# A change to a kernel

A Trainium2 kernel in raw Bass. Each change is traced through the code before it is run; then its result is given, and at the end why.

## The inputs

From the reference program:

~~~python
kernel_name = 'mk_adaln_d2_jaxref_r4_1f09a2'
~~~

The reference program's inputs, by name, type and shape:

~~~text
L0_attn_x: float32 [8, 512, 256]
L0_attn_W_ret: float32 [256, 256]
L0_attn_b_ret: float32 [256]
L0_attn_ln1_scale: float32 [256]
L0_attn_ln1_bias: float32 [256]
L0_attn_W1: float32 [256, 1024]
L0_attn_b1: float32 [1024]
L0_attn_W2: float32 [1024, 256]
L0_attn_b2: float32 [256]
L0_attn_ln2_scale: float32 [256]
L0_attn_ln2_bias: float32 [256]
L0_ffn_gate_w: float32 [256, 8]
L0_ffn_w1: float32 [8, 256, 128]
L0_ffn_b1: float32 [8, 128]
L0_ffn_w2: float32 [8, 128, 256]
L0_ffn_b2: float32 [8, 256]
L0_c: float32 [8, 256]
L0_wmod: float32 [256, 1536]
L1_attn_q_w: float32 [256, 256]
L1_attn_q_b: float32 [256]
L1_attn_k_w: float32 [256, 256]
L1_attn_k_b: float32 [256]
L1_attn_v_w: float32 [256, 256]
L1_attn_v_b: float32 [256]
L1_attn_o_w: float32 [256, 256]
L1_attn_o_b: float32 [256]
L1_attn_qn_scale: float32 [256]
L1_attn_kn_scale: float32 [256]
L1_ffn_sg_w: float32 [512, 256]
L1_ffn_su_w: float32 [512, 256]
L1_ffn_sd_w: float32 [256, 512]
L1_ffn_router_w: float32 [8, 256]
L1_ffn_routing_bias: float32 [8]
L1_ffn_wg: float32 [8, 512, 256]
L1_ffn_wu: float32 [8, 512, 256]
L1_ffn_wd: float32 [8, 256, 512]
L1_c: float32 [8, 256]
L1_wmod: float32 [256, 1536]
~~~

## The kernel

This version passes the check below. Parts that the changes do not touch are left out, as marked.

~~~python
from contextlib import ExitStack
import concourse.bass as bass
from concourse import mybir
F32 = mybir.dt.float32
F32R = mybir.dt.float32r
BF16 = mybir.dt.bfloat16
F16 = mybir.dt.float16
ALU = mybir.AluOpType
ACT = mybir.ActivationFunctionType
AX = mybir.AxisListType.X
P = 128
B, S, D = 8, 512, 256
NT = S // P
KC = D // P
F0 = 1024
MC = F0 // P
E = 8
F1 = 512
IC = F1 // P
H, HD = 16, 16
SA, CA, SB, CB = range(4)
MOD_CHUNK = (0, 1, 3, 4)
GA, GB = 2, 5
LN_EPS, RMS_EPS, SUM_EPS = 1e-5, 1e-8, 1e-8
SIG_SCALE = 2.0 ** 14
HEAD, REST = 0, 1
# ... lines 27 to 30 left out
        last = pe.matmul(out, left(i), right(j), start=n == 0, stop=n == len(steps) - 1)
    return last
class Core:
    def __init__(self, nc, ctx):
        self.nc, self.ctx, self.part_sems = nc, ctx, None
        self.x = self.sb("x", [P, B, NT, D])
# ... lines 37 to 43 stand in the diff
        self.neg_half = self.sb("neg_half", [P, B * NT])
        self.gates_dram = nc.dram_tensor("gates", [2, 2, B, D], F32, kind="Internal").ap()
        self.x_first, self.x_rest = self.sem("x_first"), self.sem("x_rest")
        self.constants = self.sem("constants")
        self.start = self.sem("start")
        self.passed = self.sem("passed")
    def sb(self, name, shape, dt=F32, ctx=None):
        return (ctx or self.ctx).enter_context(self.nc.sbuf_tensor(name, shape, dt))
    def sem(self, name):
        sem = self.nc.alloc_semaphore(name)
        if self.part_sems is not None:
            self.part_sems.append(sem)
        return sem
    def begin_part(self):
        self.part_sems = []
    def end_part(self):
        self.nc.clear_and_free_semaphores(self.part_sems)
        self.nc.all_engine_barrier()
# ... lines 62 to 68 stand in the diff
        silu_c = c.sb("silu_c", [P, 2, KC, B], ctx=ctx)
# ... lines 70 to 82 left out
        rows_done, rows_stored = c.sem("rows_done"), c.sem("rows_stored")
        heads_split, rests_split, ones_set = c.sem("heads_split"), c.sem("rests_split"), c.sem("ones_set")
        weights = ((raw_ret, w_ret), (raw_in, w_in), (raw_out, w_out))
        with nc.Block() as block:
            @block.sync
            def _(sp):
                sp.dma_start(cT[:], a["cT"]).then_inc(cond_loaded, 16)
                for l in range(2):
                    sp.dma_start(wmod[:, l], a[f"L{l}_wmod"].rearrange("(k p) n -> p k n", p=P)).then_inc(wmod_loaded, 16)
                x_in = a["L0_attn_x"].rearrange("b (t p) d -> p b t d", p=P)
                sp.dma_start(c.x[:, 0], x_in[:, 0]).then_inc(c.x_first, 16)
# ... lines 94 to 99 stand in the diff
                sp.dma_start(c.gates_dram.rearrange("l k b d -> b l k d"), gate_rows[:]).then_inc(rows_stored, 16)
                sp.wait_ge(rows_stored, 16)
                sp.dma_start(c.gate[:], c.gates_dram[0, 0].unsqueeze(0).broadcast_to([P, B, D])).then_inc(c.constants, 16)
            @block.gpsimd
            def _(pool):
                pool.memset(c.neg_half[:], -0.5).then_inc(c.start, 1)
                pool.memset(ones[:], 1.0).then_inc(ones_set, 1)
                pool.wait_ge(ones_set, 1)
                pool.affine_select(out=c.ident[:], in_=ones[:], compare_op=ALU.is_equal, fill=0.0, base=0,
                                   pattern=[[-1, P]], channel_multiplier=1).then_inc(ones_set, 1)
            @block.scalar
            def _(act):
                act.wait_ge(cond_loaded, 16)
                nc.scalar.activation(silu_c[:], cT[:], ACT.Silu).then_inc(silu_done, 1)
                for n, (raw, split) in enumerate(weights):
                    act.wait_ge(raw_loaded[n], 16)
                    nc.scalar.activation(split[:, HEAD], raw[:], ACT.Copy).then_inc(heads_split, 1)
            @block.tensor
            def _(pe):
                pe.wait_ge(silu_done, 1)
                pe.wait_ge(wmod_loaded, 32)
                for l in range(2):
                    for kind, chunk in enumerate(MOD_CHUNK):
                        for m in range(KC):
                            at = (kind * KC + m) * B
                            col = chunk * D + m * P
                            for k in range(KC):
                                last = nc.tensor.matmul(mod_ps[:, l, at:at + B], wmod[:, l, k, col:col + P],
                                                        silu_c[:, l, k, :], start=k == 0, stop=k == KC - 1)
                    last.then_inc(mod_done, 1)
                    for n, chunk in enumerate((GA, GB)):
                        for k in range(KC):
                            last = nc.tensor.matmul(gate_ps[0:B, l, n * D:(n + 1) * D], silu_c[:, l, k, :],
                                                    wmod[:, l, k, chunk * D:(chunk + 1) * D],
                                                    start=k == 0, stop=k == KC - 1)
# ... lines 135 to 140 stand in the diff
                rows = gate_rows[:].rearrange("b l k d -> b (l k d)")
                nc.vector.tensor_scalar(sign, g, 0.0, 2.0, ALU.is_ge, ALU.mult).then_inc(sign_done, 1)
                dve.wait_ge(sign_done, 1)
                nc.vector.tensor_scalar(sign, sign, -1.0, None, ALU.add).then_inc(sign_done, 1)
                dve.wait_ge(sign_done, 2)
                nc.vector.tensor_tensor(rows, g, sign, ALU.mult).then_inc(size_done, 1)
                dve.wait_ge(size_done, 1)
                nc.vector.scalar_tensor_tensor(out=rows, in0=rows, scalar=0.25, in1=sign, op0=ALU.max,
                                               op1=ALU.mult).then_inc(rows_done, 1)
                dve.wait_ge(mod_done, 2)
                for l in range(2):
                    m = mod_ps[:, l, 0:4 * KC * B].rearrange("p (i k b) -> p i k b", i=4, k=KC)
# ... lines 153 to 162 stand in the diff
        self.stats = c.sb(name + "_stats", [P, NT, 6], ctx=ctx)
        self.moments = c.sb(name + "_moments", [P, NT, 2], ctx=ctx)
        self.eps = eps
        self.shifted = c.sb(name + "_shifted", [P, NT], ctx=ctx)
        self.inv_std = c.sb(name + "_inv_std", [P, NT], ctx=ctx)
        self.stats_done, self.moments_done = c.sem(name + "_stats_done"), c.sem(name + "_moments_done")
        self.shifted_done, self.inv_done = c.sem(name + "_shifted_done"), c.sem(name + "_inv_done")
# ... lines 170 to 179 left out
    def invert(self, pool, b):
        pool.wait_ge(self.moments_done, b + 1)
        self.nc.gpsimd.tensor_tensor(self.shifted[:], self.moments[:, :, 1], self.eps, ALU.add).then_inc(
            self.shifted_done, 1)
        pool.wait_ge(self.shifted_done, b + 1)
        self.nc.gpsimd.tensor_tensor(self.inv_std[:], self.shifted[:], self.c.neg_half[:, 0:NT], ALU.pow).then_inc(
            self.inv_done, 1)
# ... lines 187 to 192 left out
def transposes(pe, c, to, tiles):
    for k in range(KC):
        for t in range(NT):
            last = pe.transpose(to[:, k, t * P:(t + 1) * P], tiles[:, t, k * P:(k + 1) * P], c.ident[:])
# ... lines 197 to 210 stand in the diff
        norm_x, norm_1 = Norm(c, ctx, "norm_x", eps[:]), Norm(c, ctx, "norm_1", eps[:])
        norm_2, norm_next = Norm(c, ctx, "norm_2", eps[:]), Norm(c, ctx, "norm_next", eps[:])
        xn, xn_next = sb("xn", [P, NT, D]), sb("xn_next", [P, NT, D])
        h, h_next = sb("h", [P, KC, S]), sb("h_next", [P, KC, S])
# ... lines 215 to 217 left out
        g = sb("g", [P, G_BUFS, S])
        hidden = sb("hidden", [P, 2, MC, S], F32R)
        gate_scale, gate_bias, y_scaled = sb("gate_scale", [P, D]), sb("gate_bias", [P, D]), sb("y_scaled", [P, NT, D])
        tp_ps = c.psum("tp_ps", 2, ctx)
# ... lines 222 to 228 stand in the diff
        h1_done, h1_split, in_done, g_done = c.sem("h1_done"), c.sem("h1_split"), c.sem("in_done"), c.sem("g_done")
        hidden_split, out_done = c.sem("hidden_split"), c.sem("out_done")
        gate_rows_done, x_biased, scaled_done, x_done = (c.sem("gate_rows_done"), c.sem("x_biased"),
                                                         c.sem("scaled_done"), c.sem("x_done"))
# ... lines 233 to 251 stand in the diff
                pool.memset(half[:], 0.5)
                pool.memset(ident_wide[:].bitcast(F32), 0.0)
                pool.memset(ones[:].bitcast(F32), 1.0)
                pool.memset(b_out_row[:].bitcast(F32), 0.0).then_inc(tables_set, 1)
                pool.wait_ge(tables_set, 1)
                for k in range(KC):
# ... lines 258 to 263 stand in the diff
                    nc.gpsimd.tensor_copy(c.hT[:, :, b, :], h_next[:]).then_inc(hT_kept, 1)
                def rest_h0(b):
                    pool.wait_ge(h0_done, b + 1)
                    nc.gpsimd.tensor_tensor(h0_parts[:, REST], h[:], h0_parts[:, HEAD].bitcast(F32),
                                            ALU.subtract).then_inc(h0_split, 1)
# ... lines 269 to 302 left out
            def _(pe):
# ... lines 304 to 459 left out
            def _(dve):
# ... lines 461 to 571 left out
                update_x(B - 1)
# ... lines 573 to 609 stand in the diff
            if lo < hi:
                nc.vector.tensor_tensor(better[:, :, lo:hi, f], value[:, :, f:f + 1].broadcast_to([P, B * NT, hi - lo]),
                                        value[:, :, lo:hi], op)
    dve.drain()
    nc.vector.tensor_reduce(count, better[:, :, :, :], AX, ALU.add)
    dve.drain()
    nc.vector.tensor_scalar(coef, count, 2.0, None, ALU.is_lt)
    dve.drain()
    nc.vector.tensor_tensor(chosen, coef, value, ALU.mult)
# ... lines 619 to 625 stand in the diff
        peak, total, inv_total = (c.sb("gate_" + n, [P, N], ctx=ctx) for n in ("peak", "total", "inv_total"))
        shifted, power, gates, count, chosen = (c.sb("gate_" + n, [P, N, E], ctx=ctx)
# ... lines 628 to 647 stand in the diff
                dve.wait_ge(power_done, 1)
                nc.vector.tensor_reduce(total[:], power[:], AX, ALU.add)
                dve.drain()
                nc.vector.reciprocal(inv_total[:], total[:])
# ... lines 652 to 660 stand in the diff
            return c.sb("e0_" + name, shape, dt, ctx)
        b_up, b_down, ones, eps = sb("b_up", [P, E]), sb("b_down", [E, D]), sb("ones", [P, 1]), sb("eps", [P, NT])
        norm = Norm(c, ctx, "e0_norm", eps[:])
        h_parts, coef = sb("h_parts", [P, 2, KC, S], F32R), sb("coef", [P, NT, E])
        coefT, acc, y = sb("coefT", [E, S]), sb("acc", [P, NT, D]), sb("y", [P, NT, D])
        g, hidden = sb("g", [P, 2, S]), sb("hidden", [P, 2, 2, S], F32R)
        xn, squares = sb("xn", [P, NT, D]), sb("squares", [P, KC, S])
        tp_ps = c.psum("e0_tp_ps", 2, ctx)
# ... lines 669 to 681 stand in the diff
            def _(pool):
                def take_coef(b):
                    if not (isinstance(b, int) and b == 0):
# ... lines 685 to 698 stand in the diff
                    if e == 0:
                        pe.wait_ge(h_split, b + 1)
                    if e >= 2 or not (isinstance(b, int) and b == 0):
                        pe.wait_ge(g_done, E * b + e - 1)
# ... lines 703 to 705 left out
                def down(b, e):
                    pe.wait_ge(hidden_split, E * b + e + 1)
# ... lines 708 to 762 left out
            def _(act):
# ... lines 764 to 786 left out
                def modulate(b, k):
                    act.wait_ge(c.start, 1)
                    act.wait_ge(xT_done, b + 1)
                    shift, scale = c.mod[:, 1, SA, k, bass.ds(b, 1)], c.mod[:, 1, CA, k, bass.ds(b, 1)]
# ... lines 791 to 814 left out
            def _(dve):
# ... lines 816 to 839 left out
                def update_x(b):
                    dve.wait_ge(c.start, 1)
                    dve.wait_ge(y_done, b + 1)
                    nc.vector.tensor_tensor(c.x[:, b], c.x[:, b], y[:], ALU.add).then_inc(x_done, 1)
                def moments(b):
                    dve.wait_ge(c.start, 1)
                    dve.wait_ge(x_done, b + 1)
                    norm.gather(lambda t: c.x[:, b, t, :])
                    norm.aggregate(dve, b)
                def normalise(b):
                    norm.apply(dve, b, xn, lambda t: c.x[:, b, t, :], xn_done)
# ... lines 851 to 857 stand in the diff
                    for e in range(E):
# ... lines 859 to 866 left out
                dve.wait_ge(c.constants, 32)
# ... lines 868 to 876 left out
def attention_part(c, a, w_qk, w_v, w_o):
# ... lines 878 to 880 left out
    with ExitStack() as ctx:
        def sb(name, shape, dt=F32):
# ... lines 883 to 891 stand in the diff
        qkT = sb("qkT", [P, 2, PAIRS, S], F32R)
# ... lines 893 to 901 left out
        o_parts = sb("o_parts", [P, 2, KC, S], F32R)
        rows, gate_bias = sb("rows", [P, NT, D]), sb("gate_bias", [P, D])
# ... lines 904 to 915 stand in the diff
        N_TABLES = 16 * 6
# ... lines 917 to 920 left out
        with nc.Block() as block:
            @block.sync
            def _(sp):
                for name, to, n in (("qk_bias", qk_bias, 2 * D), ("L1_attn_v_b", v_bias, D), ("L1_attn_o_b", o_bias, D)):
                    sp.dma_start(to[:], a[name].unsqueeze(0).broadcast_to([P, n])).then_inc(tables_loaded, 16)
                sp.dma_start(cos[:], a["cos"]).then_inc(tables_loaded, 16)
                sp.dma_start(sin[:], a["sin"]).then_inc(tables_loaded, 16)
                sp.dma_start(router_w[:], a["router_w"].rearrange("(k p) e -> p k e", p=P)).then_inc(tables_loaded, 16)
                sp.dma_start(c.gate[:], c.gates_dram[1, 0].unsqueeze(0).broadcast_to([P, B, D])).then_inc(c.constants, 16)
            @block.gpsimd
            def _(pool):
# ... lines 932 to 970 left out
                def iteration(b, after):
# ... lines 972 to 984 left out
                    norm.invert(pool, b)
                    if after is not None:
# ... lines 987 to 995 stand in the diff
                for t in range(NT):
# ... lines 997 to 1005 left out
            def _(pe):
# ... lines 1007 to 1130 left out
            def _(act):
# ... lines 1132 to 1166 left out
                def modulate(b):
                    act.wait_ge(c.start, 1)
                    act.wait_ge(xT_done, b + 1)
                    for k in range(KC):
                        last = nc.scalar.activation(h[:, k, :], o_ps[:, k, :], ACT.Identity,
                                                    bias=c.mod[:, 1, SB, k, bass.ds(b, 1)],
                                                    scale=c.mod[:, 1, CB, k, bass.ds(b, 1)])
# ... lines 1174 to 1199 left out
            def _(dve):
                def rest_of_h(b):
                    dve.wait_ge(head_done, b + 1)
                    nc.vector.tensor_tensor(h_parts[:, REST], c.hT[:, :, b, :], h_parts[:, HEAD].bitcast(F32),
                                            ALU.subtract).then_inc(h_split, 1)
                def rotate(b, t):
                    dve.wait_ge(c.start, 1)
# ... lines 1207 to 1213 stand in the diff
                    to = turned[:, buf, :].rearrange("p (h d two) -> p h d two", two=2, d=HD // 2)
# ... lines 1215 to 1230 left out
                def rests(b, t):
                    dve.wait_ge(qk_head_done, NT * b + t + 1)
                    src = rotated[:, t % 2, :].rearrange("p (i h d) -> p i h d", i=2, d=HD)
                    to, of = by_head(t).bitcast(F32R), by_head(t)
# ... lines 1235 to 1245 left out
                def sum_parts(b, pair):
# ... lines 1247 to 1256 left out
                    to = rows[:, :, 2 * pair * HD:(2 * pair + 2) * HD].rearrange("p t (n d) -> p n t d", n=2)
# ... lines 1258 to 1300 left out
                def iteration(b, after):
# ... lines 1302 to 1328 left out
                    normalise(b)
# ... lines 1330 to 1338 stand in the diff
                keep_values(0, 0)
# ... lines 1340 to 1343 left out
                    rests(0, t)
# ... lines 1345 to 1380 stand in the diff
    CHUNK = (2 * KC * F1 + IC * D) // B
    with ExitStack() as ctx:
        def sb(name, shape, dt=F32):
# ... lines 1384 to 1390 stand in the diff
        down_ps = c.psum("e1_down_ps", NT, ctx)
        (raw_loaded, w_head_done, w_split, h_head_done, h_split, gate_done, up_done, silu_done, gu_done, hidden_head_done,
         hidden_split, down_done, acc_done, y_done, x_done, stored) = (
# ... lines 1394 to 1399 stand in the diff
            at = (2 * k + which) * F1 + i * P
            return weights(buf, part)[:, at:at + P]
        def down_rows(buf, part, i):
            at = 2 * KC * F1 + i * D
            return weights(buf, part)[:, at:at + D]
# ... lines 1405 to 1411 stand in the diff
                view = out.rearrange("b (t p) d -> b p t d", p=P)
                with sp.Fori(0, B) as b:
# ... lines 1414 to 1419 stand in the diff
                    pe.wait_ge(w_split, chunks)
                    pe.wait_ge(h_split, n + 1)
# ... lines 1422 to 1428 left out
                    pe.wait_ge(acc_done, n + 1)
# ... lines 1430 to 1444 left out
            def _(act):
# ... lines 1446 to 1449 left out
                def step(n, b, buf, after, more_weights):
                    def silu_of(i):
                        act.wait_ge(gate_done, IC * n + i + 1)
                        nc.scalar.activation(silu[:, i % 2, :], gate_ps[:, i % 2, :], ACT.Silu).then_inc(silu_done, 1)
                    silu_of(0)
                    act.wait_ge(acc_done, n + 1)
                    for i in range(IC):
# ... lines 1457 to 1459 left out
                        nc.scalar.activation(hidden[:, HEAD, i, :], gu[:, i % 2, :], ACT.Copy).then_inc(hidden_head_done, 1)
                    if after is not None:
                        act.wait_ge(up_done, IC * (n + 1))
# ... lines 1463 to 1468 stand in the diff
                head_of_h(0)
                with act.Fori(0, E // 2) as q:
# ... lines 1471 to 1479 left out
            def _(dve):
# ... lines 1481 to 1488 left out
                def step(n, b, buf, after, more_weights):
# ... lines 1490 to 1509 left out
                    dve.wait_ge(down_done, n + 1)
# ... lines 1511 to 1514 left out
                    last.then_inc(acc_done, 1)
                def finish(b):
                    dve.wait_ge(acc_done, b + E * B + 2)
                    nc.vector.tensor_tensor(acc[:, b], acc[:, b], c.gate[:, b, :].unsqueeze(1).broadcast_to([P, NT, D]),
# ... lines 1519 to 1529 stand in the diff
                dve.wait_ge(c.constants, 64)
                with dve.Fori(0, E // 2) as q:
# ... lines 1532 to 1540 left out
def program(nc, a, out):
    with ExitStack() as ctx:
        c = Core(nc, ctx)
        with ExitStack() as weights:
# ... lines 1545 to 1572 stand in the diff
    return np.ascontiguousarray(v.reshape(-1, P).T)
def layout(i):
    import numpy as np
    o = {"cT": np.ascontiguousarray(np.stack([i[f"L{l}_c"].T.reshape(KC, P, B).transpose(1, 0, 2) for l in range(2)], 1))}
    for name, of in (("b_ret", "L0_attn_b_ret"), ("ln1_scale", "L0_attn_ln1_scale"), ("ln1_bias", "L0_attn_ln1_bias"),
                     ("b_in", "L0_attn_b1"), ("e0_b_up", "L0_ffn_b1"), ("qn_scale", "L1_attn_qn_scale"),
                     ("kn_scale", "L1_attn_kn_scale")):
# ... lines 1580 to 1584 left out
    for name, of in (("wqT", "L1_attn_q_w"), ("wkT", "L1_attn_k_w"), ("wvT", "L1_attn_v_w"), ("woT", "L1_attn_o_w"),
                     ("router_w", "L1_ffn_router_w")):
# ... lines 1587 to 1589 left out
    experts = []
    for gate, up, down in [tuple(i["L1_ffn_" + n] for n in ("sg_w", "su_w", "sd_w"))] + [
            tuple(i["L1_ffn_" + n][e] for n in ("wg", "wu", "wd")) for e in range(E)]:
# ... lines 1593 to 1615 left out
~~~

## The check

Each version is built for the chip and then run in the instruction-level simulator with its race detector on. The run must end, and the outputs must be finite and agree with the reference within bounds. A version can fail by a data race, a semaphore race, a deadlock, NaN or inf, wrong values, a read of memory that it has not written, or a refusal by the build. The simulator fills memory that was never written with NaN and refuses most reads of bytes that still belong to an earlier tile.

## Change 1, to the kernel above

~~~diff
--- before.py
+++ after.py
@@ -37,7 +37,8 @@
         self.hT = self.sb("hT", [P, KC, B, S])
         self.logits = self.sb("logits", [P, B, NT, E])
         self.coef = self.sb("coef", [P, B, NT, E])
-        self.square_sum = self.sb("square_sum", [P, B, NT])
+        self.mean_square = self.sb("mean_square", [P, B, NT])
+        self.inv_rms = self.sb("inv_rms", [P, B, NT])
         self.mod = self.sb("mod", [P, 2, 4, KC, B])
         self.gate = self.sb("gate", [P, B, D])
         self.ident = self.sb("ident", [P, P])
@@ -62,7 +63,7 @@
         self.part_sems = None
     def psum(self, name, n, ctx):
         return ctx.enter_context(self.nc.psum_tensor(name, [P, n, 512], F32))
-def modulation_and_weights(c, a, w_ret, w_in, w_out):
+def modulation_and_weights(c, a, tables, w_ret, w_in, w_out):
     nc = c.nc
     with ExitStack() as ctx:
         cT = c.sb("cT", [P, 2, KC, B], ctx=ctx)
@@ -94,6 +95,7 @@
                 sp.dma_start(raw_ret[:], a["L0_attn_W_ret"].rearrange("(k p) n -> p k n", p=P)).then_inc(raw_loaded[0], 16)
                 sp.dma_start(raw_in[:], a["L0_attn_W1"].rearrange("(k p) n -> p k n", p=P)).then_inc(raw_loaded[1], 16)
                 sp.dma_start(raw_out[:], a["L0_attn_W2"].rearrange("(k p) n -> p k n", p=P)).then_inc(raw_loaded[2], 16)
+                tables.load(sp, a)
                 for b in range(1, B):
                     sp.dma_start(c.x[:, b], x_in[:, b]).then_inc(c.x_rest, 16)
                 sp.wait_ge(rows_done, 1)
@@ -135,6 +137,10 @@
                     last.then_inc(gates_done, 1)
             @block.vector
             def _(dve):
+                for n, (raw, split) in enumerate(weights):
+                    dve.wait_ge(heads_split, n + 1)
+                    nc.vector.tensor_tensor(split[:, REST], raw[:], split[:, HEAD].bitcast(F32),
+                                            ALU.subtract).then_inc(rests_split, 1)
                 dve.wait_ge(gates_done, 2)
                 g = gate_ps[0:B, :, :].rearrange("b l n -> b (l n)")
                 sign = gate_sign[:].rearrange("b l k d -> b (l k d)")
@@ -153,10 +159,21 @@
                     for i in range(4):
                         nc.vector.tensor_scalar(c.mod[:, l, i], m[:, i], 1.0 if i in (CA, CB) else 0.0, None,
                                                 ALU.add).then_inc(mod_scales, 1)
-                for n, (raw, split) in enumerate(weights):
-                    dve.wait_ge(heads_split, n + 1)
-                    nc.vector.tensor_tensor(split[:, REST], raw[:], split[:, HEAD].bitcast(F32),
-                                            ALU.subtract).then_inc(rests_split, 1)
+class RetentionTables:
+    def __init__(self, c, ctx):
+        self.b_ret, self.ln1_scale, self.ln1_bias = (c.sb(n, [P, KC], ctx=ctx) for n in ("b_ret", "ln1_scale", "ln1_bias"))
+        self.b_in, self.gate_w = c.sb("b_in", [P, MC], ctx=ctx), c.sb("gate_w", [P, KC, E], ctx=ctx)
+        self.ln2_scale, self.ln2_bias = c.sb("ln2_scale", [P, D], ctx=ctx), c.sb("ln2_bias", [P, D], ctx=ctx)
+        self.b_out = c.sb("b_out", [1, D], ctx=ctx)
+        self.loaded = c.sem("tables_loaded")
+        self.LOADS = 8
+    def load(self, sp, a):
+        for name in ("b_ret", "ln1_scale", "ln1_bias", "b_in"):
+            sp.dma_start(vars(self)[name][:], a[name]).then_inc(self.loaded, 16)
+        for name in ("ln2_scale", "ln2_bias"):
+            sp.dma_start(vars(self)[name][:], a["L0_attn_" + name].unsqueeze(0).broadcast_to([P, D])).then_inc(self.loaded, 16)
+        sp.dma_start(self.b_out[:], a["L0_attn_b2"].unsqueeze(0)).then_inc(self.loaded, 16)
+        sp.dma_start(self.gate_w[:], a["L0_ffn_gate_w"].rearrange("(k p) e -> p k e", p=P)).then_inc(self.loaded, 16)
 class Norm:
     def __init__(self, c, ctx, name, eps):
         self.c, self.nc = c, c.nc
@@ -197,14 +214,14 @@
     return last
 def rows_of(ps, t):
     return ps[:, t // 2, (t % 2) * D:(t % 2 + 1) * D]
-def retention_part(c, a, w_ret, w_in, w_out):
+def retention_part(c, tables, w_ret, w_in, w_out):
     nc = c.nc
     with ExitStack() as ctx:
         def sb(name, shape, dt=F32):
             return c.sb(name, shape, dt, ctx)
-        b_ret, ln1_scale, ln1_bias = sb("b_ret", [P, KC]), sb("ln1_scale", [P, KC]), sb("ln1_bias", [P, KC])
-        b_in, gate_w = sb("b_in", [P, MC]), sb("gate_w", [P, KC, E])
-        ln2_scale, ln2_bias, b_out = sb("ln2_scale", [P, D]), sb("ln2_bias", [P, D]), sb("b_out", [1, D])
+        b_ret, ln1_scale, ln1_bias, b_in, gate_w = (tables.b_ret, tables.ln1_scale, tables.ln1_bias, tables.b_in,
+                                                    tables.gate_w)
+        ln2_scale, ln2_bias, b_out = tables.ln2_scale, tables.ln2_bias, tables.b_out
         half, eps = sb("half", [P, S]), sb("ln_eps", [P, NT])
         ident_wide = sb("ident_wide", [P, KC, D], F32R)
         ones, b_out_row = sb("ones", [P, P], F32R), sb("b_out_row", [P, D], F32R)
@@ -222,7 +239,7 @@
         ret_ps = c.psum("ret_ps", 2, ctx)
         in_ps = c.psum("in_ps", 2, ctx)
         out_ps = c.psum("out_ps", 2, ctx)
-        tables_loaded, tables_set, b_out_head = c.sem("tables_loaded"), c.sem("tables_set"), c.sem("b_out_head")
+        tables_loaded, tables_set, b_out_head = tables.loaded, c.sem("tables_set"), c.sem("b_out_head")
         xn_done, xT_done, h0_done, h0_split = c.sem("xn_done"), c.sem("xT_done"), c.sem("h0_done"), c.sem("h0_split")
         ret_done, sig_done, average_done = c.sem("ret_done"), c.sem("sig_done"), c.sem("average_done")
         sum_done, sumT_done, n1_done, n1T_done = c.sem("sum_done"), c.sem("sumT_done"), c.sem("n1_done"), c.sem("n1T_done")
@@ -233,19 +250,9 @@
         next_done, nextT_done = c.sem("next_done"), c.sem("nextT_done")
         next_h_done, hT_kept = c.sem("next_h_done"), c.sem("hT_kept")
         logits_done, logits_kept, sums_read = c.sem("logits_done"), c.sem("logits_kept"), c.sem("sums_read")
-        COLUMNS = (("b_ret", b_ret), ("ln1_scale", ln1_scale), ("ln1_bias", ln1_bias), ("b_in", b_in))
-        ROWS = (("L0_attn_ln2_scale", ln2_scale), ("L0_attn_ln2_bias", ln2_bias))
-        N_TABLES = 16 * (len(COLUMNS) + len(ROWS) + 2)
+        N_TABLES = 16 * tables.LOADS
         SET_BY_POOL = 2
         with nc.Block() as block:
-            @block.sync
-            def _(sp):
-                for name, to in COLUMNS:
-                    sp.dma_start(to[:], a[name]).then_inc(tables_loaded, 16)
-                for name, to in ROWS:
-                    sp.dma_start(to[:], a[name].unsqueeze(0).broadcast_to([P, D])).then_inc(tables_loaded, 16)
-                sp.dma_start(b_out[:], a["L0_attn_b2"].unsqueeze(0)).then_inc(tables_loaded, 16)
-                sp.dma_start(gate_w[:], a["L0_ffn_gate_w"].rearrange("(k p) e -> p k e", p=P)).then_inc(tables_loaded, 16)
             @block.gpsimd
             def _(pool):
                 pool.memset(eps[:], LN_EPS)
@@ -258,6 +265,7 @@
                     last = nc.gpsimd.tensor_copy(ident_wide[:, k, k * P:(k + 1) * P], c.ident[:])
                 last.then_inc(tables_set, 1)
                 pool.wait_ge(tables_loaded, N_TABLES)
+                pool.wait_ge(c.constants, 16)
                 def keep_hT(b):
                     pool.wait_ge(c.start, 1)
                     pool.wait_ge(next_h_done, b + 1)
@@ -573,37 +581,31 @@
                 moments_next(B - 1)
                 normalise_next(B - 1)
                 keep_logits(B - 1)
-def split_weights(c, name, weights):
+def weight_splitter(c, ctx, name, weights):
     nc = c.nc
-    with ExitStack() as ctx:
-        raw = [c.sb(f"{name}_raw_{n}", [P, split.shape[2], split.shape[3]], ctx=ctx) for n, (_, split, _) in enumerate(weights)]
-        scales = [c.sb(f"{name}_scale_{n}", [P, split.shape[2]], ctx=ctx) for n, (_, split, _) in enumerate(weights)]
-        loaded = [c.sem(f"{name}_loaded_{n}") for n in range(len(weights))]
-        scaled, heads_done, rests_done = c.sem(name + "_scaled"), c.sem(name + "_heads"), c.sem(name + "_rests")
-        with nc.Block() as block:
-            @block.sync
-            def _(sp):
-                for n, (view, split, scale) in enumerate(weights):
-                    if scale is not None:
-                        sp.dma_start(scales[n][:], scale).then_inc(loaded[n], 16)
-                    sp.dma_start(raw[n][:], view).then_inc(loaded[n], 16)
-            @block.vector
-            def _(dve):
-                for n, (view, split, scale) in enumerate(weights):
-                    dve.wait_ge(loaded[n], 16 if scale is None else 32)
-                    for k in range(split.shape[2]):
-                        last = nc.vector.tensor_scalar(raw[n][:, k, :], raw[n][:, k, :],
-                                                       1.0 if scale is None else scales[n][:, k:k + 1], None, ALU.mult)
-                    last.then_inc(scaled, 1)
-                for n, (view, split, scale) in enumerate(weights):
-                    dve.wait_ge(heads_done, n + 1)
-                    nc.vector.tensor_tensor(split[:, REST], raw[n][:], split[:, HEAD].bitcast(F32),
-                                            ALU.subtract).then_inc(rests_done, 1)
-            @block.scalar
-            def _(act):
-                for n, (view, split, scale) in enumerate(weights):
-                    act.wait_ge(scaled, n + 1)
-                    nc.scalar.activation(split[:, HEAD], raw[n][:], ACT.Copy).then_inc(heads_done, 1)
+    raw = [c.sb(f"{name}_raw_{n}", [P, split.shape[2], split.shape[3]], ctx=ctx) for n, (_, split, _) in enumerate(weights)]
+    scales = [c.sb(f"{name}_scale_{n}", [P, split.shape[2]], ctx=ctx) for n, (_, split, _) in enumerate(weights)]
+    loaded = [c.sem(f"{name}_loaded_{n}") for n in range(len(weights))]
+    scaled, head_done, rest_done = c.sem(name + "_scaled"), c.sem(name + "_head_done"), c.sem(name + "_rest_done")
+    def load(sp):
+        for n, (view, split, scale) in enumerate(weights):
+            if scale is not None:
+                sp.dma_start(scales[n][:], scale).then_inc(loaded[n], 16)
+            sp.dma_start(raw[n][:], view).then_inc(loaded[n], 16)
+    def split(pool):
+        n_scaled = 0
+        for n, (view, to, scale) in enumerate(weights):
+            pool.wait_ge(loaded[n], 16 if scale is None else 32)
+            if scale is not None:
+                for k in range(to.shape[2]):
+                    nc.gpsimd.tensor_scalar(raw[n][:, k, :], raw[n][:, k, :], scales[n][:, k:k + 1], 1.0, ALU.mult,
+                                            ALU.mult).then_inc(scaled, 1)
+                    n_scaled += 1
+                pool.wait_ge(scaled, n_scaled)
+            nc.gpsimd.tensor_copy(to[:, HEAD], raw[n][:]).then_inc(head_done, 1)
+            pool.wait_ge(head_done, n + 1)
+            nc.gpsimd.tensor_tensor(to[:, REST], raw[n][:], to[:, HEAD].bitcast(F32), ALU.subtract).then_inc(rest_done, 1)
+    return load, split
 def choose(nc, dve, value, better, count, chosen, weight_sum, coef):
     for f in range(E):
         for lo, hi, op in ((0, f, ALU.is_gt), (f + 1, E, ALU.is_ge)):
@@ -619,7 +621,7 @@
     dve.drain()
     nc.vector.tensor_reduce(weight_sum, chosen, AX, ALU.add)
     dve.drain()
-def softmax_router(c):
+def softmax_router(c, a, w_up, w_down):
     nc = c.nc
     N = B * NT
     with ExitStack() as ctx:
@@ -628,20 +630,36 @@
                                                 for n in ("shifted", "power", "values", "count", "chosen"))
         weight_sum, better = c.sb("gate_weight_sum", [P, N], ctx=ctx), c.sb("gate_better", [P, N, E, E], ctx=ctx)
         shifted_done, power_done = c.sem("gate_shifted_done"), c.sem("gate_power_done")
+        better_zeroed = c.sem("gate_better_zeroed")
+        raw_up, raw_down = c.sb("raw_up", [P, E * KC, P], ctx=ctx), c.sb("raw_down", [P, E, D], ctx=ctx)
+        up_loaded, down_loaded = c.sem("raw_up_loaded"), c.sem("raw_down_loaded")
+        heads_done, rests_done = c.sem("e0_w_heads"), c.sem("e0_w_rests")
         logits, coef = c.logits[:].rearrange("p b t e -> p (b t) e"), c.coef[:].rearrange("p b t e -> p (b t) e")
         def spread(v):
             return v[:].unsqueeze(2).broadcast_to([P, N, E])
         with nc.Block() as block:
             @block.sync
             def _(sp):
+                sp.dma_start(raw_up[:], a["L0_ffn_w1"].rearrange("e (k p) n -> p (e k) n", p=P)).then_inc(up_loaded, 16)
+                sp.dma_start(raw_down[:], a["L0_ffn_w2"].rearrange("e p n -> p e n")).then_inc(down_loaded, 16)
                 sp.dma_start(c.gate[:], c.gates_dram[0, 1].unsqueeze(0).broadcast_to([P, B, D])).then_inc(c.constants, 16)
             @block.scalar
             def _(act):
                 act.wait_ge(shifted_done, 1)
                 nc.scalar.activation(power[:], shifted[:], ACT.Exp).then_inc(power_done, 1)
+                act.wait_ge(up_loaded, 16)
+                nc.scalar.activation(w_up[:, HEAD], raw_up[:], ACT.Identity).then_inc(heads_done, 1)
+                act.wait_ge(down_loaded, 16)
+                nc.scalar.activation(w_down[:, HEAD], raw_down[:], ACT.Identity).then_inc(heads_done, 1)
+            @block.gpsimd
+            def _(pool):
+                pool.memset(better[:], 0.0).then_inc(better_zeroed, 1)
+                for n, (raw, split) in enumerate(((raw_up, w_up), (raw_down, w_down))):
+                    pool.wait_ge(heads_done, n + 1)
+                    nc.gpsimd.tensor_tensor(split[:, REST], raw[:], split[:, HEAD].bitcast(F32),
+                                            ALU.subtract).then_inc(rests_done, 1)
             @block.vector
             def _(dve):
-                nc.vector.memset(better[:], 0.0)
                 nc.vector.tensor_reduce(peak[:], logits, AX, ALU.max)
                 dve.drain()
                 nc.vector.tensor_tensor(shifted[:], logits, spread(peak), ALU.subtract).then_inc(shifted_done, 1)
@@ -652,9 +670,10 @@
                 dve.drain()
                 nc.vector.tensor_tensor(gates[:], power[:], spread(inv_total), ALU.mult)
                 dve.drain()
+                dve.wait_ge(better_zeroed, 1)
                 choose(nc, dve, gates[:], better, count[:], chosen[:], weight_sum[:], coef)
                 nc.vector.tensor_tensor(coef, coef, spread(weight_sum), ALU.mult)
-def gelu_experts_part(c, a, w_up, w_down):
+def gelu_experts_part(c, a, w_up, w_down, load_next_weights, next_weights):
     nc = c.nc
     with ExitStack() as ctx:
         def sb(name, shape, dt=F32):
@@ -669,13 +688,14 @@
         up_ps = c.psum("e0_up_ps", 2, ctx)
         down_ps = [c.psum(f"e0_down_ps_{n}", 2, ctx) for n in range(2)]
         (tables_loaded, tables_set, head_done, h_split, coef_done, coefT_done, coefT_kept, bias_done, acc_set, up_done,
-         g_done, hidden_split, down_done, acc_done, y_done, x_done, xn_done, xT_done, next_done, squares_done, kept) = (
+         g_done, hidden_split, down_done, acc_done, y_done, x_done, xn_done, xT_done, next_done, squares_done, kept, rms_done) = (
             c.sem("e0_" + n) for n in
             ("tables_loaded tables_set head_done h_split coef_done coefT_done coefT_kept bias_done acc_set up_done "
-             "g_done hidden_split down_done acc_done y_done x_done xn_done xT_done next_done squares_done kept").split())
+             "g_done hidden_split down_done acc_done y_done x_done xn_done xT_done next_done squares_done kept rms_done").split())
         with nc.Block() as block:
             @block.sync
             def _(sp):
+                load_next_weights(sp)
                 sp.dma_start(b_up[:], a["e0_b_up"]).then_inc(tables_loaded, 16)
                 sp.dma_start(b_down[:], a["L0_ffn_b2"]).then_inc(tables_loaded, 16)
             @block.gpsimd
@@ -685,14 +705,25 @@
                         pool.wait_ge(c.start, 1)
                         pool.wait_ge(coefT_done, b)
                     nc.gpsimd.tensor_copy(coef[:], c.coef[:, b]).then_inc(coef_done, 1)
+                def invert_rms(b):
+                    pool.wait_ge(c.start, 1)
+                    pool.wait_ge(kept, b + 1)
+                    nc.gpsimd.tensor_tensor(c.inv_rms[:, b], c.mean_square[:, b], c.neg_half[:, 0:NT], ALU.pow
+                                            ).then_inc(rms_done, 1)
                 pool.memset(ones[:], 1.0)
                 pool.memset(eps[:], LN_EPS).then_inc(tables_set, 1)
                 pool.wait_ge(tables_set, 1)
                 take_coef(0)
-                with pool.Fori(0, B - 1) as b:
+                next_weights(pool)
+                take_coef(1)
+                norm.invert(pool, 0)
+                with pool.Fori(1, B - 1) as b:
                     take_coef(b + 1)
+                    invert_rms(b - 1)
                     norm.invert(pool, b)
+                invert_rms(B - 2)
                 norm.invert(pool, B - 1)
+                invert_rms(B - 1)
             @block.tensor
             def _(pe):
                 def up(b, e):
@@ -851,7 +882,8 @@
                 def keep_sums(b):
                     dve.wait_ge(c.start, 1)
                     dve.wait_ge(squares_done, b + 1)
-                    nc.vector.tensor_copy(c.square_sum[:, b], tp_ps[:, 0, 0:NT]).then_inc(kept, 1)
+                    nc.vector.tensor_scalar(c.mean_square[:, b], tp_ps[:, 0, 0:NT], 1.0 / D, RMS_EPS, ALU.mult,
+                                            ALU.add).then_inc(kept, 1)
                 TAIL = {0: update_x, 1: moments, 2: normalise, 6: keep_sums}
                 def iteration(b, first=False, final=False):
                     rest_hidden(b, 0)
@@ -883,9 +915,8 @@
             return c.sb("at_" + name, shape, dt, ctx)
         qk_bias, v_bias, o_bias = sb("qk_bias", [P, 2 * D]), sb("v_bias", [P, D]), sb("o_bias", [P, D])
         cos, sin, router_w = sb("cos", [P, NT, HD]), sb("sin", [P, NT, HD]), sb("router_w", [P, KC, E])
-        eps, rms_eps = sb("eps", [P, NT]), sb("rms_eps", [P, B * NT])
+        eps = sb("eps", [P, NT])
         norm = Norm(c, ctx, "at_norm", eps[:])
-        mean_square, inv_rms = sb("mean_square", [P, B * NT]), sb("inv_rms", [P, B, NT])
         h_parts = sb("h_parts", [P, 2, KC, S], F32R)
         qk, turned, rotated = sb("qk", [P, 2, 2 * D]), sb("turned", [P, 2, 2 * D]), sb("rotated", [P, 2, 2 * D])
         wide = sb("wide", [P, 2, 4 * S])
@@ -904,12 +935,12 @@
         a_ps = c.psum("at_a_ps", 2, ctx)
         sc_ps = c.psum("at_sc_ps", 4, ctx)
         o_ps = c.psum("at_o_ps", 2, ctx)
-        (tables_loaded, tables_set, ms_done, inv_rms_done, head_done, h_split, qk_done, v_done, qk_scaled, v_kept,
+        (tables_loaded, tables_set, head_done, h_split, qk_done, v_done, qk_scaled, v_kept,
          cos_done, rot_done, sin_done, qk_head_done, qk_split, qkT_done, qkT_kept, v1_done, v_split, score_done, sig_done, sig_head_done,
          sig_split, av_done, sum_done, inv_done, heads_done, oT_done, o_head_done, o_split, proj_done, gated,
          x_biased, x_done, xn_done, xT_done, next_done, hT_kept, logits_done, logits_kept, gb_done) = (
             c.sem("at_" + n) for n in
-            ("tables_loaded tables_set ms_done inv_rms_done head_done h_split qk_done v_done qk_scaled v_kept "
+            ("tables_loaded tables_set head_done h_split qk_done v_done qk_scaled v_kept "
              "cos_done rot_done sin_done qk_head_done qk_split qkT_done qkT_kept v1_done v_split score_done sig_done sig_head_done "
              "sig_split av_done sum_done inv_done heads_done oT_done o_head_done o_split proj_done gated "
              "x_biased x_done xn_done xT_done next_done hT_kept logits_done logits_kept gb_done").split())
@@ -987,9 +1018,6 @@
                         keep_v_part(after, 2)
                 pool.memset(eps[:], LN_EPS)
                 pool.memset(v_parts[:, :, :, VW - 1], 1.0).then_inc(tables_set, 1)
-                pool.wait_ge(ms_done, 1)
-                nc.gpsimd.tensor_tensor(inv_rms[:].rearrange("p b t -> p (b t)"), mean_square[:], c.neg_half[:],
-                                        ALU.pow).then_inc(inv_rms_done, 1)
                 pool.wait_ge(tables_loaded, N_TABLES)
                 pool.wait_ge(c.constants, 48)
                 pool.wait_ge(tables_set, 1)
@@ -1207,7 +1235,7 @@
                     dve.wait_ge(qk_done, NT * b + t + 1)
                     buf = t % 2
                     nc.vector.scalar_tensor_tensor(out=qk[:, buf, :], in0=a_ps[:, buf, :],
-                                                   scalar=inv_rms[:, b, t:t + 1], in1=qk_bias[:], op0=ALU.mult,
+                                                   scalar=c.inv_rms[:, b, t:t + 1], in1=qk_bias[:], op0=ALU.mult,
                                                    op1=ALU.add).then_inc(qk_scaled, 1)
                     dve.wait_ge(qk_scaled, NT * b + t + 1)
                     src = qk[:, buf, :].rearrange("p (h d two) -> p h d two", two=2, d=HD // 2)
@@ -1330,9 +1358,6 @@
                     keep_hT(b)
                     keep_logits(b)
                     dve.wait_ge(hT_kept, b + 1)
-                nc.vector.tensor_scalar(mean_square[:], c.square_sum[:].rearrange("p b t -> p (b t)"), 1.0 / D, RMS_EPS,
-                                        ALU.mult, ALU.add).then_inc(ms_done, 1)
-                dve.wait_ge(inv_rms_done, 1)
                 dve.wait_ge(tables_loaded, N_TABLES)
                 dve.wait_ge(c.constants, 48)
                 rest_of_h(0)
@@ -1345,36 +1370,6 @@
                 with dve.Fori(0, B - 1) as b:
                     iteration(b, b + 1)
                 iteration(B - 1, None)
-def sigmoid_router(c, a):
-    nc = c.nc
-    N = B * NT
-    with ExitStack() as ctx:
-        weight_sum, inv_sum = c.sb("route_weight_sum", [P, N], ctx=ctx), c.sb("route_inv_sum", [P, N], ctx=ctx)
-        biased, probs, count, chosen = (c.sb("route_" + n, [P, N, E], ctx=ctx)
-                                        for n in ("biased", "probs", "count", "chosen"))
-        bias, better = c.sb("route_bias", [P, E], ctx=ctx), c.sb("route_better", [P, N, E, E], ctx=ctx)
-        bias_loaded, biased_done, probs_done = c.sem("route_bias_loaded"), c.sem("route_biased_done"), c.sem("route_probs_done")
-        logits, coef = c.logits[:].rearrange("p b t e -> p (b t) e"), c.coef[:].rearrange("p b t e -> p (b t) e")
-        with nc.Block() as block:
-            @block.sync
-            def _(sp):
-                sp.dma_start(bias[:], a["L1_ffn_routing_bias"].unsqueeze(0).broadcast_to([P, E])).then_inc(bias_loaded, 16)
-                sp.dma_start(c.gate[:], c.gates_dram[1, 1].unsqueeze(0).broadcast_to([P, B, D])).then_inc(c.constants, 16)
-            @block.scalar
-            def _(act):
-                act.wait_ge(biased_done, 1)
-                nc.scalar.activation(probs[:], biased[:], ACT.Sigmoid).then_inc(probs_done, 1)
-            @block.vector
-            def _(dve):
-                nc.vector.memset(better[:], 0.0)
-                dve.wait_ge(bias_loaded, 16)
-                nc.vector.tensor_tensor(biased[:], logits, bias[:].unsqueeze(1).broadcast_to([P, N, E]),
-                                        ALU.add).then_inc(biased_done, 1)
-                dve.wait_ge(probs_done, 1)
-                choose(nc, dve, probs[:], better, count[:], chosen[:], weight_sum[:], coef)
-                nc.vector.reciprocal(inv_sum[:], weight_sum[:])
-                dve.drain()
-                nc.vector.tensor_tensor(coef, chosen[:], inv_sum[:].unsqueeze(2).broadcast_to([P, N, E]), ALU.mult)
 def silu_experts_part(c, a, out):
     nc = c.nc
     NX = E + 1
@@ -1384,7 +1379,9 @@
             return c.sb("e1_" + name, shape, dt, ctx)
         raw, w = sb("raw", [P, B, CHUNK]), sb("w", [P, 2, 2, B, CHUNK], F32R)
         h_parts, hidden = sb("h_parts", [P, 2, KC, S], F32R), sb("hidden", [P, 2, IC, S], F32R)
-        silu, gu = sb("silu", [P, 2, S]), sb("gu", [P, 2, S])
+        gu_silu = sb("gu_silu", [P, 4 * S])
+        silu = gu_silu[:, 0:2 * S].rearrange("p (u s) -> p u s", u=2)
+        gu = gu_silu[:, 2 * S:].rearrange("p (u s) -> p u s", u=2)
         acc, coef = sb("acc", [P, B, NT, D]), sb("coef", [P, NX * B, NT])
         gate_ps = c.psum("e1_gate_ps", 2, ctx)
         up_ps = c.psum("e1_up_ps", 2, ctx)
@@ -1394,6 +1391,13 @@
             c.sem("e1_" + n) for n in
             ("raw_loaded w_head_done w_split h_head_done h_split gate_done up_done silu_done gu_done hidden_head_done "
              "hidden_split down_done acc_done y_done x_done stored").split())
+        N = B * NT
+        weight_sum, inv_sum = sb("weight_sum", [P, N]), sb("inv_sum", [P, N])
+        probs, count, chosen = (sb(n, [P, N, E]) for n in ("probs", "count", "chosen"))
+        bias = sb("bias", [P, E])
+        better = gu_silu[:].rearrange("p (n e f) -> p n e f", e=E, f=E)
+        bias_loaded, zeroed, biased_done, probs_done = (c.sem("e1_" + n) for n in
+                                                        ("bias_loaded", "zeroed", "biased_done", "probs_done"))
         def weights(buf, part):
             return w[:, buf, part].rearrange("p b c -> p (b c)")
         def gate_up(buf, part, k, which, i):
@@ -1405,7 +1409,9 @@
         with nc.Block() as block:
             @block.sync
             def _(sp):
+                sp.dma_start(bias[:], a["L1_ffn_routing_bias"].unsqueeze(0).broadcast_to([P, E])).then_inc(bias_loaded, 16)
                 sp.dma_start(raw[:], a["experts"][0]).then_inc(raw_loaded, 16)
+                sp.dma_start(c.gate[:], c.gates_dram[1, 1].unsqueeze(0).broadcast_to([P, B, D])).then_inc(c.constants, 16)
                 with sp.Fori(1, NX) as x:
                     sp.wait_ge(w_split, B * x)
                     sp.dma_start(raw[:], a["experts"][x]).then_inc(raw_loaded, 16)
@@ -1414,6 +1420,10 @@
                     sp.wait_ge(x_done, b + 1)
                     sp.dma_start(view[b], c.x[:, b]).then_inc(stored, 16)
                 sp.wait_ge(stored, 16 * B)
+            @block.gpsimd
+            def _(pool):
+                pool.memset(gu_silu[:], 0.0).then_inc(zeroed, 1)
+                pool.memset(acc[:], 0.0).then_inc(zeroed, 1)
             @block.tensor
             def _(pe):
                 def step(n, buf, chunks):
@@ -1463,6 +1473,9 @@
                         head_of_h(after)
                     if more_weights:
                         split_weight_heads(b, 1 - buf)
+                act.wait_ge(biased_done, 1)
+                nc.scalar.activation(probs[:], c.logits[:].rearrange("p b t e -> p (b t) e"), ACT.Sigmoid
+                                     ).then_inc(probs_done, 1)
                 act.wait_ge(raw_loaded, 16)
                 for b in range(B):
                     split_weight_heads(b, 0)
@@ -1519,11 +1532,22 @@
                                             ALU.mult).then_inc(y_done, 1)
                     dve.wait_ge(y_done, b + 1)
                     nc.vector.tensor_tensor(c.x[:, b], c.x[:, b], acc[:, b], ALU.add).then_inc(x_done, 1)
-                nc.vector.memset(acc[:], 0.0).then_inc(acc_done, 1)
+                logits = c.logits[:].rearrange("p b t e -> p (b t) e")
+                chosen_coef = c.coef[:].rearrange("p b t e -> p (b t) e")
+                dve.wait_ge(bias_loaded, 16)
+                nc.vector.tensor_tensor(logits, logits, bias[:].unsqueeze(1).broadcast_to([P, N, E]),
+                                        ALU.add).then_inc(biased_done, 1)
+                dve.wait_ge(zeroed, 1)
+                dve.wait_ge(probs_done, 1)
+                choose(nc, dve, probs[:], better, count[:], chosen[:], weight_sum[:], chosen_coef)
+                nc.vector.reciprocal(inv_sum[:], weight_sum[:])
+                dve.drain()
                 nc.vector.memset(coef[:, 0:B, :], 1.0)
-                nc.vector.tensor_copy(coef[:, B:, :].rearrange("p (e b) t -> p (b t) e", e=E),
-                                      c.coef[:].rearrange("p b t e -> p (b t) e"))
+                nc.vector.tensor_tensor(coef[:, B:, :].rearrange("p (e b) t -> p (b t) e", e=E), chosen[:],
+                                        inv_sum[:].unsqueeze(2).broadcast_to([P, N, E]), ALU.mult)
                 dve.drain()
+                dve.wait_ge(zeroed, 2)
+                dve.sem_inc(acc_done, 1)
                 for b in range(B):
                     split_weight_rests(b, b, 0)
                 rest_of_h(0, 0)
@@ -1545,28 +1569,27 @@
             w_ret = c.sb("w_ret", [P, 2, KC, D], F32R, weights)
             w_in = c.sb("w_in", [P, 2, KC, F0], F32R, weights)
             w_out = c.sb("w_out", [P, 2, MC, D], F32R, weights)
-            modulation_and_weights(c, a, w_ret, w_in, w_out)
+            tables = RetentionTables(c, weights)
+            modulation_and_weights(c, a, tables, w_ret, w_in, w_out)
             c.begin_part()
-            retention_part(c, a, w_ret, w_in, w_out)
+            retention_part(c, tables, w_ret, w_in, w_out)
             c.end_part()
-        with ExitStack() as weights:
-            w_up = c.sb("e0_w_up", [P, 2, E * KC, P], F32R, weights)
-            w_down = c.sb("e0_w_down", [P, 2, E, D], F32R, weights)
-            split_weights(c, "e0_w", ((a["L0_ffn_w1"].rearrange("e (k p) n -> p (e k) n", p=P), w_up, None),
-                                      (a["L0_ffn_w2"].rearrange("e p n -> p e n"), w_down, None)))
-            softmax_router(c)
-            gelu_experts_part(c, a, w_up, w_down)
         with ExitStack() as weights:
             w_qk = c.sb("w_qk", [P, 2, KC, 2 * D], F32R, weights)
             w_v = c.sb("w_v", [P, 2, KC, D], F32R, weights)
             w_o = c.sb("w_o", [P, 2, KC, D], F32R, weights)
-            chunks = "(k p) n -> p k n"
-            split_weights(c, "at_w", ((a["wqT"].rearrange(chunks, p=P), w_qk[:, :, :, 0:D], a["qn_scale"]),
-                                      (a["wkT"].rearrange(chunks, p=P), w_qk[:, :, :, D:2 * D], a["kn_scale"]),
-                                      (a["wvT"].rearrange(chunks, p=P), w_v, None),
-                                      (a["woT"].rearrange(chunks, p=P), w_o, None)))
+            with ExitStack() as experts:
+                w_up = c.sb("e0_w_up", [P, 2, E * KC, P], F32R, experts)
+                w_down = c.sb("e0_w_down", [P, 2, E, D], F32R, experts)
+                softmax_router(c, a, w_up, w_down)
+                chunks = "(k p) n -> p k n"
+                load_weights, split_weights = weight_splitter(
+                    c, experts, "at_w", ((a["wqT"].rearrange(chunks, p=P), w_qk[:, :, :, 0:D], a["qn_scale"]),
+                                         (a["wkT"].rearrange(chunks, p=P), w_qk[:, :, :, D:2 * D], a["kn_scale"]),
+                                         (a["wvT"].rearrange(chunks, p=P), w_v, None),
+                                         (a["woT"].rearrange(chunks, p=P), w_o, None)))
+                gelu_experts_part(c, a, w_up, w_down, load_weights, split_weights)
             attention_part(c, a, w_qk, w_v, w_o)
-        sigmoid_router(c, a)
         silu_experts_part(c, a, out)
 def _columns(v):
     import numpy as np
~~~

### Trace

1. Hunks in order.
- Core: `square_sum` becomes `mean_square` and `inv_rms`, each [P, B, NT].
- Modulation: takes `tables`. SP calls `tables.load`. DVE does the weight rests first.
- `RetentionTables`: eight tensors, semaphore `tables_loaded`.
- Retention: uses those tensors, loses its SP block, pool waits `c.constants` 16.
- `weight_splitter`: load on SP, split on pool.
- Router: `raw_up`, `raw_down`, five semaphores, heads on ACT, rests and `better` memset on pool.
- Gelu part: loads and splits the attention weights, adds `invert_rms`, `rms_done`.
- Attention: loses `ms_done`, `inv_rms_done`, and reads `c.inv_rms`.
- Silu part: absorbs the sigmoid router. `gu_silu` carries `silu`, `gu` and `better`. Pool zeroes `gu_silu` and `acc`.
- Program: nested contexts.

2. Tables. Does the count match? 4 columns + 2 rows + `b_out` + `gate_w` = 8 DMAs, `LOADS = 8`, `N_TABLES = 128`. The semaphore is allocated before `c.begin_part()`, so `end_part` does not clear it. The tensors live in `weights`, which closes after retention. Names agree: `vars(self)["b_ret"]` and the others are attributes. Whether left-out retention lines use `a`, which is no longer a parameter, cannot be seen; the printed ones do not.

3. Modulation on DVE. Can the moved rests block the gate rows that SP waits for? DVE waits `heads_split` 1, 2, 3. ACT supplies them after `silu_done` and `raw_loaded[n]`, whose DMAs SP issues before `sp.wait_ge(rows_done, 1)`. PE needs only `silu_done` and `wmod_loaded`. There is no cycle. Each raw read by DVE follows the ACT read that waited for its DMA.

4. `c.constants`. Increments reach 16 in modulation, 32 in the router, 48 in attention, 64 in the silu part. Waits 16, 32, 48, 64 stand in retention, gelu, attention and silu. Each gate load is issued one block after the readers of the earlier contents, and the earlier total was awaited there. The Trainium skill's DMA engine page says only the full 16 means the data landed; these waits are on full multiples with one load outstanding.

5. Router. ACT: Exp, then `up_loaded` 16, head of `w_up`, increment to 1; `down_loaded` 16, head of `w_down`, increment to 2. Pool waits 1 and 2 before reading raw and HEAD, so both the DMA and the head are ordered. `better` is filled by pool and DVE waits `better_zeroed` before `choose`. Nothing waits `rests_done`, so PE's read of REST in the next block rests on the Block's end. In the earlier code `affine_select` writes `c.ident` in one Block and the next copies it without a visible wait on that increment, but behind `pool.wait_ge(tables_set, 1)` on a later pool memset.

6. Splitter on pool. n=0: `loaded[0]` 32 (scale and raw), two `tensor_scalar` instructions, `scaled` waits 2; n=1: waits 4; n=2 and 3 have no scale and wait 16. Then the head copy, `head_done` n+1, and the subtract. Every dependent pair on pool has a wait. All operands are SBUF, so the ban on GpSimd in PSUM is not touched. A copy into F32R and a subtract into F32R on pool both have forms in `ident_wide` and `rest_h0`. The raw buffers are in `experts`, alive through the gelu Block.

7. Gelu pool order. `take_coef(0)`, split, `take_coef(1)` (waits `coefT_done` 1), invert(0). Trip b=1: `take_coef(2)`, `invert_rms(0)` waits `kept` 1, invert(1) waits `moments_done` 2. Trip 4: `take_coef(5)`, rms(3), invert(4). Trip 6: `take_coef(7)`, rms(5), invert(6). Then rms(6), invert(7), rms(7). All eight of each occur once.

8. Could `invert_rms` deadlock? `keep_sums(b-1)` follows `normalise(b-1)`, which needs only invert(b-1), already issued in the previous trip. `TAIL` puts update 0, moments 1, normalise 2, sums 6 in that order, so `kept` b comes before the moments of b. Pool's new wait therefore sits between things DVE produces in that order, and coefficients b+1 were taken before it. The loop body of `iteration` is partly left out, but the printed order shows no cycle.

9. RMS values. DVE writes sum/256 + 1e-8 to `c.mean_square[:, b]` with `kept`; pool reads after it and writes `c.inv_rms[:, b]`. Shapes are [P, 4] against `neg_half[:, 0:NT]`. Attention reads it in a later Block, so removing both sides of `ms_done` and `inv_rms_done` leaves no waiter.

10. Silu part, router. DVE adds bias into `c.logits` in place after `bias_loaded`; ACT waits `biased_done`, writes `probs`; DVE waits `probs_done` and `zeroed` 1. `better` needs 32·8·8 = 2048 elements, and `gu_silu` has 4·512 = 2048. `choose` writes only off-diagonal entries; the diagonal is the pool's zero. It ends with a drain, and another drain stands after the reciprocal. The output view `(b t) e` has the shape of `chosen`, [32, 8].

11. Does ACT overwrite `better` through `silu` too early? `silu_of(0)` waits `gate_done` 1; PE's gate matmul waits `w_split`, which DVE raises only in `split_weight_rests`, after `choose`, the coefficient write and `dve.drain()`. The alias is ordered.

12. `acc` is zeroed by pool as its second increment. DVE waits `zeroed` 2 and then `dve.sem_inc(acc_done, 1)`, replacing the memset's increment, so thresholds n+1 and b+E·B+2 hold. The Trainium skill warns that a sequencer increment does not signal earlier engine work; here a drain precedes it and pool's work was awaited. Pool's two memsets run in FIFO order, so value 1 means the first.

13. Space in the silu part, bytes per partition. Core: 32768+32768+1024+1024+128+128+512+8192+512+128 = 77184. Part: raw 12288, w 49152, `h_parts` 8192, hidden 16384, `gu_silu` 8192, acc 32768, coef 1152 = 128128; new 128+128+3·1024+32 = 3360. The sum is 208672 against about 208 KiB (224 KiB less 16), about 4,200 free. The gelu part is near 175 KiB, which is clear of the limit. Of semaphores, 17 go and 17 come, with one more no longer freed.

14. Weighing. No fault was found in the printed lines. The riskiest new access is `better` laid over `silu` and `gu`, closed by `pe.wait_ge(w_split, chunks)` behind `choose`. Remaining doubts are the tight space, the builder's acceptance of `sem_inc` and pool's `tensor_scalar`, and unseen uses of `a` in retention. The forecast is a pass.

Verdict before the run: it passes the check (chance of passing: 82 in 100).

### Result

The version passed the check.

## Why change 1 passed

A near version failed with a data race:

~~~text
RaceCondition: Single-core race (core 0)
READ(gate) without proper synchronization with prior op WRITE(gate) that updates constants to 16, but this READ only waited on constants >= 0. The prior op is SDMA packets on HWDGE queue of SP (qSPDynamicHW) engines 0,1,2,3,4,5,6,7,8,9,10,11,12,13,14,15 (#23 on engine 0).
Prior Instruction I-77 :  SP DMACopy wait:S[rows_stored]>=16 out=[dt.float32@gate_set:[[2048, 128], [1, 2048]]] in=[dt.float32@gates_set:[[0, 128], [1, 2048]]] queue=qSPDynamicHW mode=Copy oob_is_err=True cce_op=AluOpType.bypass single_packet=False ant_dge_precooked=True  update:S[constants]+=16
[cut]
~~~

From that version to this one:

~~~diff
--- before.py
+++ after.py
@@ -266,4 +266,5 @@
                 last.then_inc(tables_set, 1)
                 pool.wait_ge(tables_loaded, N_TABLES)
+                pool.wait_ge(c.constants, 16)
                 def keep_hT(b):
                     pool.wait_ge(c.start, 1)
~~~

It holds because retention has its own wait for the first gate load. The place easiest to break is `c.gate`: SP loads it near the end of the modulation block, after `sp.wait_ge(rows_stored, 16)`, and increments `c.constants`.

The near version lacks only `pool.wait_ge(c.constants, 16)`. Its message says the READ(gate) "only waited on constants >= 0" after I-77, SP's load that raises `constants` to 16. The end of a Block therefore did not order a DMA still in flight. The reading instruction is cut; likely it follows the pool wait directly or through semaphores.

In the kernel before, no printed line of retention waits on `c.constants`. Likely its `tables_loaded` wait covered the gate load: the table DMAs were issued on the same SP queue in retention's own block, after it. The Trainium skill's DMA page says a semaphore increment lands only after every earlier write of that SDMA engine. Change 1 puts `tables.load(sp, a)` before the gate load, so `N_TABLES` no longer says anything about it, and the explicit wait replaces it.

The rule is that the data an SP DMA writes is ordered for a pool or DVE reader by a full wait on its semaphore or on that of a later DMA on the same queue covering its engines, not by the Block's end. It comes from the message and that page.

On a chip. No chip run of this version is shown, and a pass in the simulator leaves that open.

The trace in hindsight. The forecast was right. Step 4 decided it, since it lists the `c.constants` wait of 16 in retention, but it does not see that moving `tables.load` ahead of the gate load made that wait necessary. Step 14 ranks `better` over `silu` and `gu` first instead.

Step 13 is false in "near 175 KiB": the printed tensors of the gelu part sum to 174836 bytes, 170.7 KiB; the verdict on space stands.

Step 5 rests on the Block's end for pool compute; the message shows this does not extend to a DMA on SP's queue. Steps 2, 8 and 14 lean on left-out lines. The pass settles the space, `sem_inc`, pool's `tensor_scalar` and the unseen uses of `a` for the build and simulator.

To carry over. When DMA loads are moved earlier on a queue, check which other DMA their completion wait used to cover, and whether that DMA's readers now have a wait on its own semaphore.
